# A change to a kernel

A Trainium2 kernel in raw Bass. Each change is traced through the code before it is run; then its result is given, and at the end why.

## The inputs

The reference program's inputs, by name, type and shape:

~~~text
L0_attn_a_x: float32 [16, 256, 128]
L0_attn_a_Wq: float32 [128, 128]
L0_attn_a_bq: float32 [128]
L0_attn_a_Wk: float32 [128, 128]
L0_attn_a_bk: float32 [128]
L0_attn_a_Wv: float32 [128, 128]
L0_attn_a_bv: float32 [128]
L0_attn_a_Wo: float32 [128, 128]
L0_attn_a_bo: float32 [128]
L0_attn_a_rw: float32 [16, 8, 64]
L0_attn_b_Wq: float32 [128, 128]
L0_attn_b_bq: float32 [128]
L0_attn_b_Wk: float32 [128, 128]
L0_attn_b_bk: float32 [128]
L0_attn_b_Wv: float32 [128, 128]
L0_attn_b_bv: float32 [128]
L0_attn_b_Wo: float32 [128, 128]
L0_attn_b_bo: float32 [128]
L0_ffn_wqkv: float32 [2, 128, 1536]
L0_ffn_q_scale: float32 [2, 64]
L0_ffn_k_scale: float32 [2, 64]
L0_ffn_wo: float32 [2, 512, 128]
L0_ffn_ln_g: float32 [2, 128]
L0_ffn_ln_b: float32 [2, 128]
L0_ffn_w1: float32 [2, 128, 682]
L0_ffn_b1: float32 [2, 682]
L0_ffn_w2: float32 [2, 341, 128]
L0_ffn_b2: float32 [2, 128]
~~~

## The kernel

This version passes the check below. Parts that the changes do not touch are left out, as marked.

~~~python
from contextlib import ExitStack, contextmanager
import numpy as np
import concourse.bass as bass
from concourse import mybir
F32 = mybir.dt.float32
F32R = mybir.dt.float32r
BF16 = mybir.dt.bfloat16
ACT = mybir.ActivationFunctionType
ALU = mybir.AluOpType
AX = mybir.AxisListType
P = 128
SEQS, SEQ, DIM = 16, 256, 128
TOK = SEQS * SEQ
PAIR = 2 * SEQ
PAIRS = TOK // PAIR
DEPTH = 2
HEADS, DH, WINDOW = 8, 64, 64
INNER = HEADS * DH
CHUNKS = INNER // P
HID = int(DIM * 4 * 2 / 3)
# ... lines 21 to 26 left out
def rotary_tables():
    half = np.arange(0, DH, 2, dtype=np.float64)
# ... lines 29 to 56 left out
def load_block(nc, K):
    with nc.Block() as block:
        @block.sync
        def _(sp):
            sp.dma_start(K.ident[:], K.d["c_ident"]).then_inc(K.s.const_in, 16)
            sp.dma_start(K.tok[:], K.d["L0_attn_a_x"].rearrange("b (u p) c -> p (b u) c", p=P)).then_inc(K.s.x_in, 16)
            sp.dma_start(K.rot[:], K.d["c_rot"]).then_inc(K.s.const_in, 16)
            sp.dma_start(K.rsum[:, 0, 0, 0:2 * P], K.d["c_mask"]).then_inc(K.s.const_in, 16)
            sp.dma_start(K.mean_w[:], K.d["c_mean"]).then_inc(K.s.const_in, 16)
            sp.dma_start(K.cent_w[:], K.d["c_cent"]).then_inc(K.s.const_in, 16)
            sp.wait_ge(K.s.const_in, 16 * 5)
        @block.gpsimd
        def _(pool):
            for semaphore in K.s.primed:
                pool.sem_inc(semaphore, 1)
            pool.memset(K.eps[:], EPS_LN)
            pool.memset(K.ssb[:], SS_BIAS)
            pool.memset(K.rsb[:], float(20.0 * np.log(2.0)))
        @block.tensor
        def _(pe):
            pe.wait_ge(K.s.const_in, 16 * 5)
            pe.wait_ge(K.s.x_in, 16)
            for j in range(PAIRS):
                if j >= 2:
                    pe.wait_ge(K.s.xt_out, j - 1)
                for q in range(4):
                    mm = pe.transpose(K.proj[j % 2][:, q * P:(q + 1) * P], K.tok[:, 4 * j + q, :], K.ident[:])
                mm.then_inc(K.s.xt_done, 1)
        @block.vector
        def _(dve):
            dve.wait_ge(K.s.const_in, 16 * 5)
            dve.tensor_copy(K.mask[:], K.rsum[:, 0, 0, 0:2 * P])
            dve.tensor_copy(K.identb[:], K.ident[:])
            for j in range(PAIRS):
                dve.wait_ge(K.s.xt_done, j + 1)
                dve.tensor_copy(K.X[:, j * PAIR:(j + 1) * PAIR], K.proj[j % 2][:]).then_inc(K.s.xt_out, 1)
def store_block(nc, K):
    with nc.Block() as block:
        @block.vector
        def _(dve):
            for j in range(PAIRS):
                sl = slice(j * PAIR, (j + 1) * PAIR)
                dve.tensor_tensor(K.X[:, sl], K.X[:, sl], K.Y[:, sl], ALU.add).then_inc(K.s.fin_sum, 1)
            for j in range(PAIRS):
                dve.wait_ge(K.s.fin_t, j + 1)
                dve.tensor_copy(K.tok[:, 4 * j:4 * j + 4, :], K.proj[j % 2][:].rearrange("p (q c) -> p q c", c=P)).then_inc(K.s.fin_out, 1)
        @block.tensor
        def _(pe):
            for j in range(PAIRS):
                pe.wait_ge(K.s.fin_sum, j + 1)
                if j >= 2:
                    pe.wait_ge(K.s.fin_out, j - 1)
                for q in range(4):
                    t0 = j * PAIR + q * P
                    mm = pe.transpose(K.proj[j % 2][:, q * P:(q + 1) * P], K.X[:, t0:t0 + P], K.ident[:])
                mm.then_inc(K.s.fin_t, 1)
        @block.sync
        def _(sp):
            out = K.out.rearrange("b (u p) c -> p (b u) c", p=P)
            for j in range(PAIRS):
                sp.wait_ge(K.s.fin_out, j + 1)
                sp.dma_start(out[:, 4 * j:4 * j + 4, :], K.tok[:, 4 * j:4 * j + 4, :]).then_inc(K.s.stored, 16)
            sp.wait_ge(K.s.stored, 16 * PAIRS)
def norm_block(nc, K, n, add_y=False, shift=False, affine=False, split=False):
    S = K.s
# ... lines 122 to 126 left out
            def _(pool):
                pool.memset(K.lns[:], 0.0)
    with nc.Block() as block:
# ... lines 130 to 151 left out
        def _(pe):
            with pe.Fori(0, HALF_RUN) as i:
                g = n * HALF_RUN + i
                for b in range(2):
                    pe.wait_ge(S.ln_src, 2 * g + b + 1)
                    pe.wait_ge(S.ln_cent, 1 + 2 * g + b)
                    pe.matmul(K.proj[b][:], K.mean_w[:], K.lns[:, b], start=True, stop=True).then_inc(S.ln_mean, 1)
                for b in range(2):
                    pe.wait_ge(S.ln_sq, 2 * g + b + 1)
                    pe.matmul(K.sc[b][:], K.mean_w[:], K.lnq[:, b], start=True, stop=True).then_inc(S.ln_var, 1)
# ... lines 162 to 175 left out
        def _(dve):
            with dve.Fori(0, HALF_RUN) as i:
# ... lines 178 to 185 left out
                for b in range(2):
                    t0 = (i * 2 + b) * PAIR
                    sl = bass.ds(t0, PAIR)
# ... lines 189 to 194 left out
                for b in range(2):
                    if split:
                        t0 = (i * 2 + b) * PAIR
                        sl = bass.ds(t0, PAIR)
# ... lines 199 to 207 left out
    S = K.s
# ... lines 209 to 251 left out
def attention_block(nc, K, n):
    S = K.s
    pt = K.pt
# ... lines 255 to 258 left out
    slot = lambda t: 3 * (t // 2) + 2 * (t % 2)
    with nc.Block() as block:
# ... lines 261 to 283 left out
        def _(pe):
# ... lines 285 to 303 left out
            def scores(i):
# ... lines 305 to 314 left out
                for s in range(2):
                    for w in (1, 0, 3, 2):
                        first = s * SEQ + max(0, w - 1) * WINDOW
                        keys = slice(first, s * SEQ + (w + 1) * WINDOW)
                        rows = slice(s * SEQ + w * WINDOW, s * SEQ + (w + 1) * WINDOW)
                        at = s * SEQ + w // 2 * P
                        for e in range(2):
                            r = slice(e * DH, (e + 1) * DH)
                            mm = pe.matmul(K.sc[e][w % 2 * 64:w % 2 * 64 + 64, at:at + keys.stop - keys.start],
# ... lines 324 to 326 left out
            def turn_probabilities(i):
                for e in range(2):
                    pe.wait_ge(S.f_pn, 2 * TILES * n + 2 * i + e + 1)
                    pe.wait_ge((S.f_tq, S.f_tk)[e], TILES * n + min(i + LEAD, TILES))
                    for k in range(4):
                        mm = pe.transpose(pt[e][:, tokens(k)], K.prob[:, i % 2, e, k], K.ident[:])
                    mm.then_inc(S.f_pt, 1)
            def attend(i):
# ... lines 335 to 343 left out
                for s in range(2):
                    for k, (q0, q1) in enumerate(((0, P), (P, P + 64), (P + 64, SEQ))):
                        for e in range(2):
# ... lines 347 to 349 left out
                            mm = pe.matmul(K.ob[e * DH:(e + 1) * DH, s * SEQ + q0:s * SEQ + q1],
                                           K.v[:, b, 3 * s + k, hc], K.ptb[:, r, e, blk, q], start=True, stop=True)
                mm.then_inc(S.f_pv, 1)
            def turn_tile(i, j, w):
# ... lines 354 to 358 left out
                for c in range(CHUNKS):
                    mm = pe.transpose(pt[w][:, tokens(c)], K.sm[:, j % 2, w, tokens(c)], K.ident[:])
                mm.then_inc((S.f_ttq, S.f_ttk)[w], 1)
            def project(i):
                p, c = divmod(i, 4)
                pe.wait_ge(S.f_ot, TILES * n + i + 1)
                if c == 0 and p >= 1:
                    pe.wait_ge(S.f_y, PAIRS * n + p)
                pe.matmul(K.ss[:], K.wo[:, c], K.ot[:, c], start=(c == 0), stop=(c == CHUNKS - 1)).then_inc(S.f_wo, 1)
# ... lines 368 to 385 left out
        def _(dve):
# ... lines 387 to 408 left out
            def maxima(i):
                for e in range(2):
                    dve.wait_ge(S.f_sc, 2 * TILES * n + 2 * i + e + 1)
                    dve.tensor_reduce(K.nmax[:, e], blocks(K.sc[e][:]), AX.X, ALU.max, negate=True).then_inc(S.f_mx, 1)
# ... lines 413 to 417 left out
            def inverses(i):
                dve.wait_ge(S.f_ex, 2 * TILES * n + 2 * i + 2)
                dve.reciprocal(K.rden[:, i % 2], K.den[:, i % 2]).then_inc(S.f_rd, 1)
# ... lines 421 to 426 left out
            def residual(p):
                sl = slice(p * PAIR, (p + 1) * PAIR)
                dve.wait_ge(S.f_wo, TILES * n + 4 * (p + 1))
                dve.tensor_tensor(K.Y[:, sl], K.ss[:], K.Y[:, sl], ALU.add).then_inc(S.f_y, 1)
# ... lines 431 to 457 left out
        def _(act):
# ... lines 459 to 465 left out
            def exponentials(i):
                r = i % 2
                for e in range(2):
# ... lines 469 to 471 left out
                    for k in range(4):
                        ins = act.activation(K.prob[:, r, e, k], K.sc[e][:, tokens(k)], ACT.Exp,
                                             bias=K.nmax[:, e, k:k + 1], accum_out=K.den[:, r, e, k:k + 1])
# ... lines 475 to 480 left out
            def keep_output(i):
# ... lines 482 to 484 left out
                act.copy(K.ot[:, i % 4], K.ob[:]).then_inc(S.f_ot, 1)
            def keep_values(m):
# ... lines 487 to 490 left out
                act.copy(K.v[:, q % 2, slot(t)], K.ob[:]).then_inc(S.f_ve, 1)
            def inverse_norms(j):
                act.wait_ge(S.f_cl, TILES * n + j + 1)
                act.activation(K.lss[:], K.ssc[:], ACT.Ln, scale=SS_SCALE, bias=K.ssb[:]).then_inc(S.f_ln, 1)
# ... lines 495 to 497 left out
                act.activation(K.rnt[:, j % 2], K.lss[:], ACT.Exp, scale=-0.5, bias=K.rsb[:]).then_inc(S.f_rn, 1)
            def keep_queries(j):
# ... lines 500 to 503 left out
                act.copy(K.qT[:, q % 2, :, tokens(t)], blocks(pt[0][:])).then_inc(S.f_tq, 1)
# ... lines 505 to 521 left out
        def _(pool):
            def normalise(i):
                r = i % 2
                for e in range(2):
                    pool.wait_ge(S.f_rd, TILES * n + i + 1)
                    pool.tensor_tensor(K.prob[:, r, e], K.prob[:, r, e], K.rden[:, r, e].unsqueeze(2).broadcast_to([P, 4, P]),
                                       ALU.mult).then_inc(S.f_pn, 1)
            def sums(j):
                r = j % 2
                for w in range(2):
# ... lines 532 to 534 left out
                    pool.tensor_tensor(K.sm[:, r, w], K.m1[:, r, w], K.m2[:, r, w], ALU.add).then_inc(S.f_sum, 1)
            def scale(j):
                r = j % 2
                for w in (1, 0):
                    pool.wait_ge(S.f_sum, 2 * TILES * n + 2 * j + w + 1)
                    pool.wait_ge(S.f_rn, TILES * n + j + 1)
                    pool.tensor_tensor(heads(K.sm[:, r, w]), heads(K.sm[:, r, w]),
                                       K.rnt[:, r, w * HEADS:(w + 1) * HEADS].unsqueeze(2).broadcast_to([P, HEADS, DH]),
                                       ALU.mult).then_inc(S.f_scl, 1)
            def low_parts(q):
                pool.wait_ge(S.f_hi, PAIRS * n + q + 1)
                pool.tensor_tensor(K.hlo[:, q % 2], K.hs[:, q % 2], K.hhi[:, q % 2].bitcast(F32), ALU.subtract).then_inc(S.f_lo, 1)
# ... lines 547 to 557 left out
def mlp_block(nc, K, n):
    S = K.s
# ... lines 560 to 564 left out
    with nc.Block() as block:
        @block.sync
        def _(sp):
            for k, (p0, p1) in enumerate(SHIFTS):
                c0, c1 = p0 * PAIR, p1 * PAIR
                sp.dma_start(K.shifted[0:64, c0:c1], K.Y[0:64, c0:c1]).then_inc(S.g_h[k], 16)
                sp.dma_start(K.shifted[64:128, c0:c1].rearrange("p (s t) -> p s t", t=SEQ)[:, :, 1:SEQ],
                             K.Y[64:128, c0:c1].rearrange("p (s t) -> p s t", t=SEQ)[:, :, 0:SEQ - 1]).then_inc(S.g_h[k], 16)
        @block.gpsimd
        def _(pool):
            pool.memset(K.shifted[64:128].rearrange("p (s t) -> p s t", t=SEQ)[:, :, 0:1], 0.0).then_inc(S.g_z, 1)
        @block.tensor
        def _(pe):
# ... lines 578 to 591 left out
            def up(x):
# ... lines 593 to 597 left out
                for side in (1, 0):
                    bank = (K.proj if side else K.sc)[x % 2]
# ... lines 600 to 603 left out
                    lo = side * HID + h0
                    pe.matmul(bank[0:hn, :], K.w1_hi[:, lo:lo + hn], K.hhi[:, b], start=True, stop=False)
                    pe.matmul(bank[0:hn, :], K.w1_hi[:, lo:lo + hn], K.hlo[:, b], start=False, stop=False)
                    pe.matmul(bank[0:hn, :], K.w1_lo[:, lo:lo + hn], K.hhi[:, b], start=False, stop=True).then_inc(S.up, 1)
            def down(x):
# ... lines 609 to 616 left out
                pe.matmul(K.ob[:], K.w2[0:hn, m], K.u[0:hn, x % 2], start=(m == 0), stop=(m == NM - 1)).then_inc(S.dn, 1)
# ... lines 618 to 629 left out
        def _(act):
# ... lines 631 to 636 left out
            def inverse_root(p):
                act.wait_ge(S.g_var, PAIRS * n + p + 1)
                act.activation(K.lnl[:, p % 2], var[p % 2][:], ACT.Ln, bias=K.eps[:]).then_inc(S.g_ln, 1)
# ... lines 640 to 642 left out
                act.activation(K.lnr[:, p % 2], K.lnl[:, p % 2], ACT.Exp, scale=-0.5).then_inc(S.g_rs, 1)
            def gelu(x):
# ... lines 645 to 649 left out
                act.activation(K.gl[0:hn, x % 2], K.proj[x % 2][0:hn, :], ACT.Gelu,
                               bias=K.colb[0:hn, 2 * m + 1:2 * m + 2]).then_inc(S.gl, 1)
# ... lines 652 to 660 left out
        def _(dve):
            def normal(p):
                dve.wait_ge(S.g_rs, PAIRS * n + p + 1)
                dve.scalar_tensor_tensor(K.normed[:, pair(p)], cent[p % 4][:], K.colp[:, 0:1], K.lnr[:, p % 2],
                                         ALU.mult, ALU.mult).then_inc(S.g_t, 1)
            def split(p):
# ... lines 667 to 670 left out
                dve.tensor_scalar(K.hhi[:, b], K.normed[:, pair(p)], K.colp[:, 1:2], None, ALU.add).then_inc(S.g_hi, 1)
                dve.wait_ge(S.g_hi, PAIRS * n + p + 1)
                dve.scalar_tensor_tensor(K.hlo[:, b], K.normed[:, pair(p)], K.colp[:, 1:2], K.hhi[:, b].bitcast(F32),
                                         ALU.add, ALU.subtract).then_inc(S.g_lo, 1)
            def gate(x):
# ... lines 676 to 679 left out
                if x >= 2:
                    dve.wait_ge(S.dn, UPS * n + x - 1)
                dve.scalar_tensor_tensor(K.u[0:hn, x % 2], K.sc[x % 2][0:hn, :], K.colb[0:hn, 2 * m:2 * m + 1],
                                         K.gl[0:hn, x % 2], ALU.add, ALU.mult).then_inc(S.u, 1)
            def residual(p):
                dve.wait_ge(S.dn, UPS * n + NM * (p + 1))
                dve.scalar_tensor_tensor(K.Y[:, pair(p)], K.ob[:], K.colp[:, 2:3], K.Y[:, pair(p)], ALU.add, ALU.add).then_inc(S.ff_y, 1)
# ... lines 687 to 701 left out
def linear_attention_block(nc, K, A):
    S = K.s
    d = K.d
    maps = (K.proj[0], K.proj[1], K.sc[0], K.sc[1])
    proj, kvt, num, den = K.pt[0], K.pt[1], K.ob, K.ss
    with nc.Block() as block:
        @block.gpsimd
        def _(pool):
            pool.memset(A.bd[:], 0.0).then_inc(S.a_zero, 1)
            pool.memset(A.k2[:], 0.0)
            pool.memset(A.v[:], 1.0)
            pool.memset(A.eps[:], A_EPS)
        @block.sync
        def _(sp):
# ... lines 716 to 719 left out
            sp.dma_start(A.bv[:], d["L0_attn_a_bv"].partition_broadcast(P)).then_inc(S.a_in, 16)
# ... lines 721 to 725 left out
        def _(dve):
            dve.wait_ge(S.a_in, 16 * (9 + A_HEADS))
            dve.tensor_copy(A.w_hi[:], A.w[:, 0:3]).then_inc(S.a_whi, 1)
            dve.wait_ge(S.a_whi, 1)
            dve.tensor_tensor(A.w_lo[:], A.w[:, 0:3], A.w_hi[:].bitcast(F32), ALU.subtract)
    with nc.Block() as block:
        @block.tensor
        def _(pe):
# ... lines 734 to 737 left out
            def query_key(g, w):
                sl = slice(g * PAIR, (g + 1) * PAIR)
# ... lines 740 to 743 left out
                split_product(proj[:], (A.w_hi[:, w], A.w_lo[:, w]), (K.HI[:, sl], K.LO[:, sl])).then_inc(S.a_q, 1)
            def values(g):
                pe.wait_ge(S.a_qk, 2 * g + 2)
                for t in range(4):
                    ts = slice(g * PAIR + t * P, g * PAIR + (t + 1) * P)
                    mm = split_product(proj[:, t * P:(t + 1) * P], (K.HI[:, ts], K.LO[:, ts]), (A.w_hi[:, 2], A.w_lo[:, 2]))
                mm.then_inc(S.a_q, 1)
# ... lines 751 to 770 left out
            def key_values(g, s):
# ... lines 772 to 776 left out
                for r in range(2):
                    for u in range(2):
                        for c in range(4):
                            m, t, at = 2 * c + r, 2 * s + u, (2 * s + r) * P
                            mm = pe.matmul(kvt[32 * c:32 * c + 32, at:at + P], A.v[:, b, t, m], A.kp[:, t, m * P:(m + 1) * P],
                                           start=(u == 0), stop=(u == 1))
                mm.then_inc(S.a_kv, 1)
            def turn(g):
                pe.wait_ge(S.a_kve, g + 1)
                for x in range(4):
                    mm = pe.transpose(kvt[:, x * P:(x + 1) * P], A.kvs[:, x * P:(x + 1) * P], K.ident[:])
                mm.then_inc(S.a_t, 1)
            def attend(g, s):
# ... lines 790 to 796 left out
                for kind, bank in enumerate((num, den)):
                    for r in range(2):
                        for c in range(4):
                            mm = pe.matmul(bank[32 * c:32 * c + 32, s * SEQ:(s + 1) * SEQ], A.k2[:, s, r, 2 * c + kind],
                                           A.qp[:, b, 2 * c + r, s * SEQ:(s + 1) * SEQ], start=(r == 0), stop=(r == 1))
                mm.then_inc(S.a_o, 1)
            def project(g):
                pe.wait_ge(S.a_on, g + 1)
                pe.matmul(num[:], A.w[:, 3], A.on[:], start=True, stop=True).then_inc(S.a_w, 1)
# ... lines 806 to 808 left out
            for g in range(PAIRS + 1):
                now, after, before = g < PAIRS, g + 1 < PAIRS, g >= 1
# ... lines 811 to 837 left out
        def _(act):
            act.preload_act_table_set("natural_log_exp_and_others")
            def keep(g, w):
                act.wait_ge(S.a_q, 3 * g + w + 1)
                if g >= 2:
                    act.wait_ge((S.a_fq, S.a_fk)[w], 8 * (g - 1))
                act.activation((A.q, A.k)[w][:, g % 2], proj[:], ACT.Identity, bias=A.b[:, w:w + 1]).then_inc(S.a_qk, 1)
# ... lines 845 to 853 left out
            def inverse(g):
                act.wait_ge(S.a_o, 2 * g + 2)
                act.activation(A.lnd[:], den[:], ACT.Ln, bias=A.eps[:]).then_inc(S.a_ln, 1)
# ... lines 857 to 859 left out
                act.activation(A.rd[:], A.lnd[:], ACT.Exp, scale=-1.0).then_inc(S.a_rd, 1)
            keep(0, 0)
            keep(0, 1)
            for g in range(PAIRS + 1):
                now, after, before = g < PAIRS, g + 1 < PAIRS, g >= 1
# ... lines 865 to 878 left out
        def _(pool):
            for g in range(PAIRS):
                for x in range(4):
                    a, jp = divmod(x, 2)
                    for kk in range(2):
                        j = 2 * jp + kk
                        part = A.kp[:, 2 * a:2 * a + 2, j * 256:(j + 1) * 256]
                        pool.wait_ge(S.a_kr, 8 * g + 2 * x + kk + 1)
                        pool.tensor_tensor(part, part, A.eps[:].unsqueeze(2).broadcast_to([P, 2, 256]), ALU.add).then_inc(S.a_ke, 1)
        @block.vector
        def _(dve):
            def keep_values(g):
# ... lines 891 to 893 left out
                dve.tensor_tensor(A.v[:, g % 2, :, :, 0:16], proj[:].rearrange("p (t m d) -> p t m d", t=4, d=16),
                                  A.bv[:].rearrange("p (m d) -> p m d", d=16).unsqueeze(1).broadcast_to([P, 4, A_M, 16]),
                                  ALU.add).then_inc(S.a_v, 1)
            def positive(g, x):
                a, jp = divmod(x, 2)
                for kk in range(2):
# ... lines 900 to 903 left out
                    dve.tensor_scalar(A.qp[:, g % 2, m], maps[2 + kk][:], 0.0, A_EPS, ALU.max, ALU.add).then_inc(S.a_qe, 1)
# ... lines 905 to 907 left out
            def select(g):
# ... lines 909 to 911 left out
                for r in range(2):
                    ins = dve.tensor_tensor(A.k2[:, :, r, :, 16 * r:16 * r + 16],
                                            kvt[:].rearrange("p (s r c d) -> p s r c d", s=2, r=2, d=16)[:, :, r],
                                            A.hm[:].unsqueeze(1).unsqueeze(1).broadcast_to([P, 2, A_M, 16]), ALU.mult)
                ins.then_inc(S.a_k2, 1)
            def divide(g):
# ... lines 918 to 920 left out
                dve.tensor_tensor(A.on[:], num[:], A.rd[:], ALU.mult).then_inc(S.a_on, 1)
            def residual(g):
                sl = slice(g * PAIR, (g + 1) * PAIR)
                dve.wait_ge(S.a_w, g + 1)
                dve.scalar_tensor_tensor(K.X[:, sl], num[:], A.b[:, 2:3], K.X[:, sl], ALU.add, ALU.add).then_inc(S.a_x, 1)
            keep_values(0)
            for g in range(PAIRS + 1):
                now, after, before = g < PAIRS, g + 1 < PAIRS, g >= 1
                if now:
                    positive(g, 0)
                if before:
                    select(g - 1)
                if g >= 2:
                    residual(g - 2)
# ... lines 935 to 937 left out
                    positive(g, 3)
                if after:
                    keep_values(g + 1)
                if before:
                    divide(g - 1)
                if now:
                    keep_key_values(g)
            residual(PAIRS - 1)
B_HEADS, B_G, B_DH = 16, 16, 8
B_T = SEQ // B_HEADS
B_ROWS = 2
# ... lines 949 to 962 stand in the diff
            pool.memset(B.rd[:], 0.0)
            pool.memset(B.ks[:].bitcast(F32), 0.0)
        @block.sync
# ... lines 966 to 1079 stand in the diff
            def spread(q):
                pe.wait_ge(S.b_z, q + 1)
                for ah in range(2):
# ... lines 1083 to 1134 stand in the diff
                                            src.unsqueeze(3).broadcast_to([P, 4, 4, B_T]),
# ... lines 1136 to 1188 stand in the diff
        self.x_in = new("x_in")
        self.xt_done = new("xt_done")
        self.xt_out = new("xt_out")
        self.fin_sum = new("fin_sum")
        self.fin_t = new("fin_t")
        self.fin_out = new("fin_out")
        self.stored = new("stored")
        self.ln_src = new("ln_src")
        self.ln_mean = new("ln_mean")
        self.ln_cent = new("ln_cent")
        self.ln_sq = new("ln_sq")
        self.ln_var = new("ln_var")
        self.ln_log = new("ln_log")
        self.ln_rstd = new("ln_rstd")
        self.ln_nrm = new("ln_nrm")
# ... lines 1204 to 1206 left out
        self.w_hi = new("w_hi")
# ... lines 1208 to 1253 left out
        self.dn = new("dn")
# ... lines 1255 to 1267 left out
        self.a_kve = new("a_kve")
        self.a_t = new("a_t")
        self.a_k2 = new("a_k2")
        self.a_o = new("a_o")
        self.a_ln = new("a_ln")
        self.a_rd = new("a_rd")
        self.a_on = new("a_on")
        self.a_w = new("a_w")
        self.a_x = new("a_x")
        self.b_in = new("b_in")
        self.b_whi = new("b_whi")
        self.b_full = new("b_full")
# ... lines 1280 to 1286 stand in the diff
        self.b_ex = new("b_ex")
        self.b_rd = new("b_rd")
        self.b_rc = new("b_rc")
        self.b_rs = new("b_rs")
        self.b_kh = new("b_kh")
        self.b_tr = new("b_tr")
        self.b_mx = new("b_mx")
        self.b_r = new("b_r")
        self.b_z = new("b_z")
# ... lines 1296 to 1303 stand in the diff
    with ExitStack() as ctx:
        def sb(name, shape, dt=F32):
            return ctx.enter_context(nc.sbuf_tensor(f"ffn{rep}_" + name, shape, dt))
        K.wqkv_hi = sb("wqkv_hi", [P, 3, INNER], F32R)
        K.wqkv_lo = sb("wqkv_lo", [P, 3, INNER], F32R)
        K.w1_hi = sb("w1_hi", [P, 6 * P], F32R)[:, 0:2 * HID]
        K.w1_lo = sb("w1_lo", [P, 6 * P], F32R)[:, 0:2 * HID]
        K.wo = sb("wo", [P, CHUNKS, P])
        K.w2 = sb("w2", [P, 3, P])
        K.colb = sb("colb", [P, 6])
        K.cols = sb("cols", [P, 4, DH])
        K.tab = sb("tab", [P, 2, 4, DH])
        K.hhi = sb("hhi", [P, 2, PAIR], F32R)
        K.hlo = sb("hlo", [P, 2, PAIR], F32R)
        K.v = sb("v", [P, 2, 6, INNER])
        K.ss16 = sb("ss16", [P, 2 * HEADS])
        K.ssc = sb("ssc", [P, 2 * HEADS])
        K.lss = sb("lss", [P, 2 * HEADS])
        K.rnt = sb("rnt", [P, 2, 2 * HEADS])
        K.nmax = sb("nmax", [P, 2, 4])
        K.den = sb("den", [P, 2, 2, 4])
        K.rden = sb("rden", [P, 2, 2, 4])
        K.prob = sb("prob", [P, 2, 2, 4, P])
        K.ptb = sb("ptb", [P, 2, 2, 4, P])
        K.ot = sb("ot", [P, CHUNKS, PAIR])
        K.m1, K.m2, K.sm = K.pa, K.pb, K.rsum
        K.sq, K.hs = K.rn[:, 0], K.rn[:, 1]
        K.qT = sb("qT", [P, 2, CHUNKS, PAIR])
        K.kT = sb("kT", [P, 2, CHUNKS, PAIR])
        K.normed, K.shifted = (x[:].rearrange("p b c t -> p (b c t)") for x in (K.qT, K.kT))
        K.stage = K.v[:].rearrange("p a b c -> p (a b c)")
        K.stage1 = K.ot[:].rearrange("p a b -> p (a b)")[:, 0:2 * HID]
        with nc.Block() as block:
            @block.gpsimd
            def _(pool):
                pool.memset(K.hs, 0.0)
        with nc.Fori(0, DEPTH) as l:
# ... lines 1341 to 1344 left out
def linear_attention(nc, K):
    with ExitStack() as ctx:
        def sb(name, shape, dt=F32):
            return ctx.enter_context(nc.sbuf_tensor("linear_" + name, shape, dt))
        A = Bag()
# ... lines 1350 to 1352 left out
        A.bv = sb("bv", [P, P])
        A.hm = sb("hm", [P, 16])
        A.bd = sb("bd", [P, 4 * A_F])
        A.w_hi = sb("w_hi", [P, 3, P], F32R)
        A.w_lo = sb("w_lo", [P, 3, P], F32R)
# ... lines 1358 to 1365 left out
        A.rd = sb("rd", [P, PAIR])
        A.on = sb("on", [P, PAIR])
        linear_attention_block(nc, K, A)
def column_attention(nc, K):
    with ExitStack() as ctx:
        def sb(name, shape, dt=F32):
            return ctx.enter_context(nc.sbuf_tensor("column_" + name, shape, dt))
        B = Bag()
        B.w = sb("w", [P, 4, P])
        B.b = sb("b", [P, 4])
        B.bs = sb("bs", [P, 2])
        B.w_hi = sb("w_hi", [P, 3, P], F32R)
        B.w_lo = sb("w_lo", [P, 3, P], F32R)
        B.full = sb("full", [P, 2, PAIR])
        B.hi = sb("hi", [P, 2, PAIR], F32R)
        B.lo = sb("lo", [P, 2, PAIR], F32R)
        B.qs = sb("qs", [P, 2, B_G, B_RUN], F32R)
        B.ks = sb("ks", [P, 2, B_G, B_RUN], F32R)
        B.kh = sb("kh", [P, 2, B_RUN // B_T, SEQ], F32R)
        B.E = sb("E", [P, 8, 2, SEQ])
        B.nm = sb("nm", [P, 8, 2])
        B.dn = sb("dn", [P, 8, 2])
        B.rd = sb("rd", [P, 4, 4, 2, 4])
        B.r = sb("r", [P, SEQ])
# ... lines 1390 to 1397 stand in the diff
    with nc.sbuf_tensor(stage + "_HI", [P, TOK], F32R) as K.HI, nc.sbuf_tensor(stage + "_LO", [P, TOK], F32R) as K.LO:
        yield
def build(nc, d, out):
    with ExitStack() as ctx:
        K = Bag()
        K.d, K.out = d, out
        K.s = Semaphores(lambda name: ctx.enter_context(nc.semaphore(name)))
        def sb(name, shape, dt=F32):
            return ctx.enter_context(nc.sbuf_tensor(name, shape, dt))
        def ps(name):
            return ctx.enter_context(nc.psum_tensor(name, [P, 512], F32))
        K.X = sb("X", [P, TOK])
        K.Y = sb("Y", [P, TOK])
        K.tok = K.Y[:].rearrange("p (j c) -> p j c", c=P)
        K.ident = sb("ident", [P, P])
        K.identb = sb("identb", [P, P], BF16)
        K.rot = sb("rot", [P, 2, 4, DH])
        K.mask = sb("mask", [P, 2 * P], BF16)
        K.mean_w = sb("mean_w", [P, P])
        K.cent_w = sb("cent_w", [P, P])
        K.eps = sb("eps", [P, 1])
        K.ssb = sb("ssb", [P, 1])
        K.rsb = sb("rsb", [P, 1])
        K.colp = sb("colp", [P, 3])
        K.rn = sb("rn", [P, 2, 2, PAIR])
        K.pa = sb("pa", [P, 2, 2, PAIR])
        K.pb = sb("pb", [P, 2, 2, PAIR])
        K.rsum = sb("rsum", [P, 2, 2, PAIR])
        K.lns, K.lnd, K.lnq, K.lnl, K.lnr, K.lnf, K.lng = (
            K.pa[:, 0], K.pa[:, 1], K.pb[:, 0], K.pb[:, 1], K.rsum[:, 0], K.rsum[:, 1], K.rn[:, 0])
        K.gl = K.pa[:, 0]
        K.u = K.pa[:, 1]
        K.proj = [ps("proj0"), ps("proj1")]
        K.sc = [ps("sc0"), ps("sc1")]
        K.pt = [ps("pt0"), ps("pt1")]
        K.ss, K.ob = ps("ss"), ps("ob")
# ... lines 1434 to 1447 left out
OUT_SHAPE = (SEQS, SEQ, DIM)
def kernel(**inputs):
# ... lines 1450 to 1453 left out
    d = {k: nc.dram_tensor(k, a.shape, mybir.dt.from_np(a.dtype), kind="ExternalInput").ap() for k, a in arrays.items()}
    out = nc.dram_tensor("out", OUT_SHAPE, F32, kind="ExternalOutput").ap()
# ... lines 1456 to 1458 left out
~~~

## The check

Each version is built for the chip and then run in the instruction-level simulator with its race detector on. The run must end, and the outputs must be finite and agree with the reference within bounds. A version can fail by a data race, a semaphore race, a deadlock, NaN or inf, wrong values, a read of memory that it has not written, or a refusal by the build. The simulator fills memory that was never written with NaN and refuses most reads of bytes that still belong to an earlier tile.

## Change 1, to the kernel above

~~~diff
--- before.py
+++ after.py
@@ -949,14 +949,16 @@
 B_RUN = SEQ // B_ROWS
 B_STEP = P // B_ROWS
 B_PER = 4 // B_ROWS
-B_ORDER = (0, 2, 1, 3)
-B_LOADS = 16 * 8 * B_ROWS
+B_HALVES = ((0, 2), (1, 3))
+B_WRITES = 16 * 4 * 4
+B_LOADS = 16 * 8
 B_SCALE = float(np.float32(1.0 / np.sqrt(DIM)))
 def column_attention_block(nc, K, B):
     S = K.s
     d = K.d
     score_banks = (K.proj[0], K.proj[1], K.sc[0], K.sc[1])
     row_banks = (K.ss, K.pt[1])
+    written, loaded = (S.b_out0, S.b_out1), (S.b_ld0, S.b_ld1)
     with nc.Block() as block:
         @block.gpsimd
         def _(pool):
@@ -966,114 +968,122 @@
         def _(sp):
             for k, name in enumerate(("Wq", "Wk", "Wv", "Wo")):
                 sp.dma_start(B.w[:, k], d["L0_attn_b_" + name]).then_inc(S.b_in, 16)
-            for k, name in enumerate(("bq", "bk", "bv", "bo")):
-                sp.dma_start(B.b[:, k:k + 1], d["L0_attn_b_" + name].rearrange("(p o) -> p o", o=1)).then_inc(S.b_in, 16)
+            for k, name in enumerate(("bq", "bk")):
+                for x in range(B_DH):
+                    sp.dma_start(B.b[x * B_G:(x + 1) * B_G, k:k + 1],
+                                 d["L0_attn_b_" + name].rearrange("(g x o) -> x g o", x=B_DH, o=1)[x], allow_slow_non_contiguous=True).then_inc(S.b_in, 16)
+            for k, name in enumerate(("bv", "bo")):
+                sp.dma_start(B.b[:, 2 + k:3 + k], d["L0_attn_b_" + name].rearrange("(p o) -> p o", o=1)).then_inc(S.b_in, 16)
             sp.dma_start(B.sel[:], d["c_sel"]).then_inc(S.b_in, 16)
             sp.dma_start(B.dm[:], d["c_dm"]).then_inc(S.b_in, 16)
         @block.vector
         def _(dve):
-            dve.wait_ge(S.b_in, 16 * 10)
-            dve.tensor_copy(B.w_hi[:], B.w[:, 0:3]).then_inc(S.b_whi, 1)
+            dve.wait_ge(S.b_in, 16 * 24)
+            by_x = lambda w: w.rearrange("p j (x g) -> p j x g", g=B_G)
+            by_g = lambda w: w.rearrange("p j (g x) -> p j x g", x=B_DH)
+            dve.tensor_copy(by_x(B.w_hi[:, 0:2]), by_g(B.w[:, 0:2])).then_inc(S.b_whi, 1)
+            dve.tensor_copy(B.w_hi[:, 2], B.w[:, 2]).then_inc(S.b_whi, 1)
             dve.tensor_scalar(B.bs[:], B.b[:, 0:2], B_SCALE, None, ALU.mult)
-            dve.wait_ge(S.b_whi, 1)
-            dve.tensor_tensor(B.w_lo[:], B.w[:, 0:3], B.w_hi[:].bitcast(F32), ALU.subtract)
-    with nc.Block() as block:
-        @block.tensor
-        def _(pe):
-            with pe.Fori(0, PAIRS) as g:
-                sl = bass.ds(g * PAIR, PAIR)
-                for j in range(3):
-                    bank = (K.proj[0], K.proj[1], K.sc[0])[j]
-                    pe.wait_ge(S.b_full, 1 + 3 * g + j)
-                    pe.matmul(bank[:], B.w_hi[:, j], K.HI[:, sl], start=True, stop=False)
-                    pe.matmul(bank[:], B.w_hi[:, j], K.LO[:, sl], start=False, stop=False)
-                    pe.matmul(bank[:], B.w_lo[:, j], K.HI[:, sl], start=False, stop=True).then_inc(S.b_proj, 1)
-        @block.vector
-        def _(dve):
-            with dve.Fori(0, PAIRS) as g:
-                sl = bass.ds(g * PAIR, PAIR)
-                for j in range(2):
-                    dve.wait_ge(S.b_proj, 3 * g + j + 1)
-                    dve.wait_ge(S.b_lo, 1 + 2 * g + j)
-                    dve.tensor_scalar(B.full[:, j], K.proj[j][:], B_SCALE, B.bs[:, j:j + 1], ALU.mult, ALU.add).then_inc(S.b_full, 1)
-                dve.wait_ge(S.b_proj, 3 * g + 3)
-                dve.tensor_scalar(K.Y[:, sl], K.sc[0][:], B.b[:, 2:3], None, ALU.add).then_inc(S.b_full, 1)
-        @block.scalar
-        def _(act):
-            with act.Fori(0, PAIRS) as g:
-                for j in range(2):
-                    act.wait_ge(S.b_full, 1 + 3 * g + j + 1)
-                    act.wait_ge(S.b_out, 1 + 64 * g)
-                    act.copy(B.hi[:, j], B.full[:, j]).then_inc(S.b_hi, 1)
-        @block.gpsimd
-        def _(pool):
-            with pool.Fori(0, PAIRS) as g:
-                for j in range(2):
-                    pool.wait_ge(S.b_hi, 2 * g + j + 1)
-                    pool.tensor_tensor(B.lo[:, j], B.full[:, j], B.hi[:, j].bitcast(F32), ALU.subtract).then_inc(S.b_lo, 1)
-        @block.sync
-        def _(sp):
-            with sp.Fori(0, PAIRS) as g:
-                sl = bass.ds(g * PAIR, PAIR)
-                for j in range(2):
-                    sp.wait_ge(S.b_lo, 1 + 2 * g + j + 1)
-                    sp.dma_start(B.scr[2 * j, :, sl], B.hi[:, j].bitcast(F32)).then_inc(S.b_out, 16)
-                    sp.dma_start(B.scr[2 * j + 1, :, sl], B.lo[:, j].bitcast(F32)).then_inc(S.b_out, 16)
-            sp.wait_ge(S.b_out, 1 + 64 * PAIRS)
+            dve.wait_ge(S.b_whi, 2)
+            dve.tensor_tensor(by_x(B.w_lo[:, 0:2]), by_g(B.w[:, 0:2]), by_x(B.w_hi[:, 0:2].bitcast(F32)), ALU.subtract)
+            dve.tensor_tensor(B.w_lo[:, 2], B.w[:, 2], B.w_hi[:, 2].bitcast(F32), ALU.subtract)
+    bank = lambda g, j: score_banks[j] if g == 0 else K.ob
     with nc.Block() as block:
         @block.sync
         def _(sp):
-            def load(q, s, landed):
+            def write(g):
+                for j in range(2):
+                    sp.wait_ge(S.b_lo, 2 * g + j + 1)
+                    for k, half in enumerate((B.hi, B.lo)):
+                        for u in range(4):
+                            s, r = divmod(u, 2)
+                            sp.dma_start(B.scr[2 * j + k, 2 * g + s, r].rearrange("x g t -> (x g) t"),
+                                         half[:, j, u * B_RUN:(u + 1) * B_RUN].bitcast(F32)).then_inc(written[g % 2], 16)
+            def load(q):
+                g, s = q // 2, q % 2
+                sp.wait_ge(written[g % 2], B_WRITES * (g // 2 + 1))
+                if q >= 2:
+                    sp.wait_ge(S.b_sc, 16 * (q - 2) + 16)
                 for r in range(B_ROWS):
-                    toks = bass.ds(q * SEQ + r * B_RUN, B_RUN)
-                    for c in range(4):
-                        rows = slice(r * B_STEP + c * B_DH, r * B_STEP + (c + 1) * B_DH)
-                        for dst, part in ((B.qs[rows, s], c % 2), (B.ks[rows, s], 2 + c // 2)):
-                            sp.dma_start(dst.bitcast(F32), B.scr[part, :, toks].rearrange(
-                                "(g x) t -> x g t", x=B_DH)).then_inc(landed, 16)
-            load(0, 0, S.b_ld0)
-            load(1, 1, S.b_ld1)
-            with sp.Fori(0, PAIRS - 1) as i:
-                for s in range(2):
-                    q = 2 * i + s
-                    sp.wait_ge(S.b_sc, 1 + 16 * q + 16)
-                    load(q + 2, s, (S.b_ld0, S.b_ld1)[s])
+                    for c in range(2):
+                        for part, dst in ((c, (c, c + 2)), (2 + c, (2 * c, 2 * c + 1))):
+                            tile = B.qs if part < 2 else B.ks
+                            for e in dst:
+                                rows = slice(r * B_STEP + e * B_DH, r * B_STEP + (e + 1) * B_DH)
+                                sp.dma_start(tile[rows, s].bitcast(F32), B.scr[part, q, r]).then_inc(loaded[s], 16)
+            write(0)
+            load(0)
+            load(1)
+            write(1)
+            for i in range(PAIRS - 1):
+                load(2 * i + 2)
+                if i + 2 < PAIRS:
+                    write(i + 2)
+                load(2 * i + 3)
         @block.gpsimd
         def _(pool):
-            for q in range(SEQS):
+            def parts(g):
+                for j in range(2):
+                    pool.wait_ge(S.b_full, 3 * g + j + 1)
+                    if g >= 1:
+                        pool.wait_ge(written[(g - 1) % 2], B_WRITES * ((g - 1) // 2 + 1))
+                    pool.tensor_copy(B.hi[:, j], B.full[:, j]).then_inc(S.b_hi, 1)
+                    pool.wait_ge(S.b_hi, 2 * g + j + 1)
+                    pool.tensor_tensor(B.lo[:, j], B.full[:, j], B.hi[:, j].bitcast(F32), ALU.subtract).then_inc(S.b_lo, 1)
+            def reorder(q):
                 s = q % 2
-                pool.wait_ge((S.b_ld0, S.b_ld1)[s], B_LOADS * (q // 2 + 1))
-                pool.wait_ge(S.b_sc, 1 + 16 * max(q - 1, 0))
+                pool.wait_ge(loaded[s], B_LOADS * (q // 2 + 1))
+                if q >= 2:
+                    pool.wait_ge(S.b_sc, 16 * (q - 2) + 16)
                 pool.tensor_copy(B.kh[:, s].rearrange("p a (g t) -> p a g t", t=B_T),
                                  B.ks[:, s].rearrange("p g (a t) -> p a g t", t=B_T)).then_inc(S.b_kh, 1)
+            parts(0)
+            parts(1)
+            reorder(0)
+            reorder(1)
+            for i in range(PAIRS - 1):
+                if i + 2 < PAIRS:
+                    parts(i + 2)
+                reorder(2 * i + 2)
+                reorder(2 * i + 3)
         @block.tensor
         def _(pe):
-            def row_sums(q, s, G):
-                pe.wait_ge(S.b_rd, 4 * q + G + 1)
-                if G == 0 and not (isinstance(q, int) and q == 0):
-                    pe.wait_ge(S.b_rc, q)
-                bank = row_banks[s]
+            def product(g, j):
+                sl = slice(g * PAIR, (g + 1) * PAIR)
+                if 3 * g + j > 3:
+                    pe.wait_ge(S.b_full, 3 * g + j)
+                pe.matmul(bank(g, j)[:], B.w_hi[:, j], K.HI[:, sl], start=True, stop=False)
+                pe.matmul(bank(g, j)[:], B.w_hi[:, j], K.LO[:, sl], start=False, stop=False)
+                pe.matmul(bank(g, j)[:], B.w_lo[:, j], K.HI[:, sl], start=False, stop=True).then_inc(S.b_proj, 1)
+            def scores(q, G, h):
+                if G == 0 and h == 0:
+                    pe.wait_ge(loaded[q % 2], B_LOADS * (q // 2 + 1))
+                    pe.wait_ge(S.b_kh, q + 1)
+                    if q == 0:
+                        pe.wait_ge(S.b_full, 3)
+                for n, c in enumerate(B_HALVES[h]):
+                    r, at = c // B_PER, c % B_PER * 4 + G
+                    rows = slice(r * B_STEP, r * B_STEP + 4 * B_DH)
+                    if q or G:
+                        pe.wait_ge(S.b_ex, 32 * q + 8 * G + 4 * h + 2 * n - 6)
+                    for bt in range(2):
+                        mm = pe.matmul(score_banks[c][:, bt * SEQ:(bt + 1) * SEQ],
+                                       B.kh[rows, q % 2, at, bt * P:(bt + 1) * P],
+                                       B.qs[rows, q % 2, :, at * B_T:(at + 1) * B_T], start=True, stop=True)
+                    mm.then_inc(S.b_sc, 1)
+            def row_sums(q, G, h):
+                pe.wait_ge(S.b_rd, 8 * q + 2 * G + h + 1)
+                if G == 0 and h == 0 and q >= 2:
+                    pe.wait_ge(S.b_rc, q - 1)
                 for bt in range(2):
-                    for c in B_ORDER:
-                        mm = pe.matmul(bank[32 * c:32 * c + 4, 0:SEQ], B.rd[:, G, c, bt], B.E[:, 4 * (G % 2) + c, bt],
+                    for c in B_HALVES[h]:
+                        mm = pe.matmul(row_banks[q % 2][32 * c:32 * c + 4, 0:SEQ], B.rd[:, G, c, bt], B.E[:, 4 * (G % 2) + c, bt],
                                        start=(G == 0 and bt == 0), stop=(G == 3 and bt == 1))
                 mm.then_inc(S.b_rs, 1)
-            def scores(q, s, half, G):
-                if G == 0:
-                    pe.wait_ge((S.b_ld0, S.b_ld1)[s], B_LOADS * (half + 1))
-                    pe.wait_ge(S.b_kh, q + 1)
-                for n, c in enumerate(B_ORDER):
-                    r, at = c // B_PER, c % B_PER * 4 + G
-                    rows = slice(r * B_STEP, r * B_STEP + 4 * B_DH)
-                    pe.wait_ge(S.b_ex, 8 + 32 * q + 8 * G + 2 * n - 6)
-                    for bt in range(2):
-                        mm = pe.matmul(score_banks[c][:, bt * SEQ:(bt + 1) * SEQ],
-                                       B.kh[rows, s, at, bt * P:(bt + 1) * P],
-                                       B.qs[rows, s, :, at * B_T:(at + 1) * B_T], start=True, stop=True)
-                    mm.then_inc(S.b_sc, 1)
             def turn(q):
-                pe.wait_ge(S.b_rc, 1 + q + 1)
-                pe.wait_ge(S.b_o, 1 + q)
+                pe.wait_ge(S.b_rc, q + 1)
+                if q >= 1:
+                    pe.wait_ge(S.b_x, q)
                 for ah in range(2):
                     mm = pe.transpose(K.pt[0][:, ah * P:(ah + 1) * P], B.r[:, ah * P:(ah + 1) * P], K.ident[:])
                 mm.then_inc(S.b_tr, 1)
@@ -1083,52 +1093,63 @@
                     mm = pe.matmul(K.pt[0][:, SEQ:2 * SEQ], B.sel[:, ah], B.z[:, ah], start=(ah == 0), stop=(ah == 1))
                 mm.then_inc(S.b_r, 1)
             def project(q):
-                pe.wait_ge(S.b_o, 1 + q + 1)
-                pe.wait_ge(S.b_x, 1 + q)
-                pe.matmul(K.ob[:, 0:SEQ], B.w[:, 3], B.o, start=True, stop=True).then_inc(S.b_wo, 1)
-            def sequence(q, s, half, after):
-                scores(q, s, half, 0)
-                if after:
-                    row_sums(q - 1, 1 - s, 3)
-                scores(q, s, half, 1)
-                row_sums(q, s, 0)
-                if after:
-                    turn(q - 1)
-                scores(q, s, half, 2)
-                row_sums(q, s, 1)
-                if after:
-                    spread(q - 1)
-                scores(q, s, half, 3)
-                row_sums(q, s, 2)
-                if after:
-                    project(q - 1)
-            sequence(0, 0, 0, False)
-            with pe.Fori(0, PAIRS - 1) as i:
-                for s in (1, 0):
-                    sequence(2 * i + 2 - s, s, i + 1 - s, True)
-            sequence(SEQS - 1, 1, PAIRS - 1, True)
-            row_sums(SEQS - 1, 1, 3)
+                pe.wait_ge(S.b_o, q + 1)
+                pe.matmul(K.pt[0][:, 0:SEQ], B.w[:, 3], B.o[:], start=True, stop=True).then_inc(S.b_wo, 1)
+            for g in range(2):
+                for j in range(3):
+                    product(g, j)
+            for q in range(SEQS):
+                for G in range(4):
+                    before = (q, G - 1) if G else (q - 1, 3)
+                    scores(q, G, 0)
+                    if before[0] >= 0:
+                        row_sums(*before, 0)
+                    scores(q, G, 1)
+                    g = (q + 3) // 2
+                    if 2 <= g < PAIRS:
+                        if q % 2 and G <= 1:
+                            product(g, G)
+                        if q % 2 == 0 and G == 0:
+                            product(g, 2)
+                    if q >= 1 and G >= 1:
+                        (turn, spread, project)[G - 1](q - 1)
+                    if before[0] >= 0:
+                        row_sums(*before, 1)
+            row_sums(SEQS - 1, 3, 0)
+            row_sums(SEQS - 1, 3, 1)
             turn(SEQS - 1)
             spread(SEQS - 1)
             project(SEQS - 1)
         @block.vector
         def _(dve):
-            def maxima(q, G):
-                for n, c in enumerate(B_ORDER):
-                    dve.wait_ge(S.b_sc, 1 + 16 * q + 4 * G + n + 1)
+            def keep(g, j):
+                dve.wait_ge(S.b_proj, 3 * g + j + 1)
+                if j == 2:
+                    dve.tensor_scalar(K.Y[:, g * PAIR:(g + 1) * PAIR], bank(g, j)[:], B.b[:, 2:3], None, ALU.add).then_inc(S.b_full, 1)
+                    return
+                if g >= 1:
+                    dve.wait_ge(S.b_lo, 2 * (g - 1) + j + 1)
+                dve.tensor_scalar(B.full[:, j], bank(g, j)[:], B_SCALE, B.bs[:, j:j + 1], ALU.mult, ALU.add).then_inc(S.b_full, 1)
+            def maxima(q, G, h):
+                for n, c in enumerate(B_HALVES[h]):
+                    dve.wait_ge(S.b_sc, 16 * q + 4 * G + 2 * h + n + 1)
                     dve.tensor_reduce(B.nm[:, 4 * (G % 2) + c], score_banks[c][:].rearrange("p (b a) -> p b a", b=2),
                                       AX.X, ALU.max, negate=True).then_inc(S.b_mx, 1)
-            def inverses(q, G):
-                dve.wait_ge(S.b_ex, 8 + 32 * q + 8 * G + 8)
-                dve.wait_ge(S.b_rs, 1 + 4 * q + G)
-                dve.reciprocal(B.rd[:, G, :, :, G], B.dn[:, 4 * (G % 2):4 * (G % 2) + 4]).then_inc(S.b_rd, 1)
-            def take(q, s):
-                dve.wait_ge(S.b_rs, 2 + 4 * q + 4)
-                dve.wait_ge(S.b_tr, 1 + q)
-                dve.tensor_copy(B.r[:], row_banks[s][:, 0:SEQ]).then_inc(S.b_rc, 1)
+            def inverses(q, G, h):
+                dve.wait_ge(S.b_ex, 32 * q + 8 * G + 4 * h + 4)
+                if q >= 1:
+                    dve.wait_ge(S.b_rs, 8 * (q - 1) + 2 * G + h + 1)
+                k = 4 * (G % 2) + h
+                dve.reciprocal(B.rd[:, G, h:4:2, :, G], B.dn[:, k:k + 3:2]).then_inc(S.b_rd, 1)
+            def take(q):
+                dve.wait_ge(S.b_rs, 8 * q + 8)
+                if q >= 1:
+                    dve.wait_ge(S.b_tr, q)
+                dve.tensor_copy(B.r[:], row_banks[q % 2][:, 0:SEQ]).then_inc(S.b_rc, 1)
             def widen(q):
-                dve.wait_ge(S.b_tr, 1 + q + 1)
-                dve.wait_ge(S.b_r, 1 + q)
+                dve.wait_ge(S.b_tr, q + 1)
+                if q >= 1:
+                    dve.wait_ge(S.b_r, q)
                 for ah in range(2):
                     src = K.pt[0][:, ah * P:(ah + 1) * P].rearrange("p (c k) -> p c k", k=32)[:, :, 0:4]
                     ins = dve.tensor_tensor(B.z[:, ah].rearrange("p (c k t) -> p c k t", c=4, k=4),
@@ -1136,53 +1157,53 @@
                                             B.dm[:].unsqueeze(1).unsqueeze(1).broadcast_to([P, 4, 4, B_T]), ALU.mult)
                 ins.then_inc(S.b_z, 1)
             def weigh(q):
-                dve.wait_ge(S.b_r, 1 + q + 1)
-                dve.wait_ge(S.b_wo, 1 + q)
-                dve.tensor_tensor(B.o, K.pt[0][:, SEQ:2 * SEQ], K.Y[:, bass.ds(q * SEQ, SEQ)], ALU.mult).then_inc(S.b_o, 1)
+                dve.wait_ge(S.b_r, q + 1)
+                dve.wait_ge(S.b_full, 3 * (q // 2) + 3)
+                if q >= 1:
+                    dve.wait_ge(S.b_wo, q)
+                dve.tensor_tensor(B.o[:], K.pt[0][:, SEQ:2 * SEQ], K.Y[:, q * SEQ:(q + 1) * SEQ], ALU.mult).then_inc(S.b_o, 1)
             def residual(q):
-                sl = bass.ds(q * SEQ, SEQ)
-                dve.wait_ge(S.b_wo, 1 + q + 1)
-                dve.scalar_tensor_tensor(K.X[:, sl], K.ob[:, 0:SEQ], B.b[:, 3:4], K.X[:, sl], ALU.add, ALU.add).then_inc(S.b_x, 1)
-            def sequence(q, s, after):
-                maxima(q, 0)
-                if after:
-                    inverses(q - 1, 3)
-                maxima(q, 1)
-                inverses(q, 0)
-                if after:
-                    take(q - 1, 1 - s)
-                maxima(q, 2)
-                inverses(q, 1)
-                if after:
-                    widen(q - 1)
-                maxima(q, 3)
-                inverses(q, 2)
-                if after:
-                    weigh(q - 1)
-                    residual(q - 1)
-            sequence(0, 0, False)
-            with dve.Fori(0, PAIRS - 1) as i:
-                for s in (1, 0):
-                    sequence(2 * i + 2 - s, s, True)
-            sequence(SEQS - 1, 1, True)
-            inverses(SEQS - 1, 3)
-            take(SEQS - 1, 1)
+                sl = slice(q * SEQ, (q + 1) * SEQ)
+                dve.wait_ge(S.b_wo, q + 1)
+                dve.scalar_tensor_tensor(K.X[:, sl], K.pt[0][:, 0:SEQ], B.b[:, 3:4], K.X[:, sl], ALU.add, ALU.add).then_inc(S.b_x, 1)
+            for g in range(2):
+                for j in range(3):
+                    keep(g, j)
+            for q in range(SEQS):
+                for G in range(4):
+                    before = (q, G - 1) if G else (q - 1, 3)
+                    for h in range(2):
+                        if before[0] >= 0:
+                            inverses(*before, h)
+                        maxima(q, G, h)
+                    if q >= 1:
+                        (take, widen, weigh, residual)[G](q - 1)
+                    g = (q + 3) // 2
+                    if 2 <= g < PAIRS:
+                        if q % 2 and G <= 1:
+                            keep(g, G)
+                        if q % 2 == 0 and G == 0:
+                            keep(g, 2)
+            inverses(SEQS - 1, 3, 0)
+            inverses(SEQS - 1, 3, 1)
+            take(SEQS - 1)
             widen(SEQS - 1)
             weigh(SEQS - 1)
             residual(SEQS - 1)
         @block.scalar
         def _(act):
             act.preload_act_table_set("exp_and_others")
-            with act.Fori(0, SEQS) as q:
+            for q in range(SEQS):
                 for G in range(4):
-                    for n, c in enumerate(B_ORDER):
-                        slot = 4 * (G % 2) + c
-                        act.wait_ge(S.b_mx, 16 * q + 4 * G + n + 1)
-                        if n == 0:
-                            act.wait_ge(S.b_rs, 1 + 4 * q + G)
-                        for bt in range(2):
-                            act.activation(B.E[:, slot, bt], score_banks[c][:, bt * SEQ:(bt + 1) * SEQ], ACT.Exp,
-                                           bias=B.nm[:, slot, bt:bt + 1], accum_out=B.dn[:, slot, bt:bt + 1]).then_inc(S.b_ex, 1)
+                    for h in range(2):
+                        for n, c in enumerate(B_HALVES[h]):
+                            slot = 4 * (G % 2) + c
+                            act.wait_ge(S.b_mx, 16 * q + 4 * G + 2 * h + n + 1)
+                            if n == 0 and (q or G >= 2):
+                                act.wait_ge(S.b_rs, 8 * q + 2 * G + h - 3)
+                            for bt in range(2):
+                                act.activation(B.E[:, slot, bt], score_banks[c][:, bt * SEQ:(bt + 1) * SEQ], ACT.Exp,
+                                               bias=B.nm[:, slot, bt:bt + 1], accum_out=B.dn[:, slot, bt:bt + 1]).then_inc(S.b_ex, 1)
 class Semaphores:
     def __init__(self, new):
         self.const_in = new("const_in")
@@ -1280,7 +1301,8 @@
         self.b_proj = new("b_proj")
         self.b_lo = new("b_lo")
         self.b_hi = new("b_hi")
-        self.b_out = new("b_out")
+        self.b_out0 = new("b_out0")
+        self.b_out1 = new("b_out1")
         self.b_ld0 = new("b_ld0")
         self.b_ld1 = new("b_ld1")
         self.b_sc = new("b_sc")
@@ -1296,8 +1318,7 @@
         self.b_o = new("b_o")
         self.b_wo = new("b_wo")
         self.b_x = new("b_x")
-        self.primed = (self.ln_cent, self.ln_nrm, self.b_full, self.b_lo, self.b_out, self.b_sc, self.b_rc,
-                       self.b_tr, self.b_wo, self.b_x, self.b_r, self.b_o, self.b_rs, self.b_rs) + 8 * (self.b_ex,)
+        self.primed = (self.ln_cent, self.ln_nrm)
 class Bag:
     pass
 def ffn(nc, K, rep):
@@ -1390,8 +1411,8 @@
         B.z = sb("z", [P, 2, SEQ])
         B.sel = sb("sel", [P, 2, P])
         B.dm = sb("dm", [P, B_T])
-        B.o = B.full[:, 0, 0:SEQ]
-        B.scr = nc.dram_tensor("qk_parts", [4, P, TOK], F32, kind="Internal").ap()
+        B.o = sb("o", [P, SEQ])
+        B.scr = nc.dram_tensor("qk_parts", [4, SEQS, B_ROWS, B_DH, B_G, B_RUN], F32, kind="Internal").ap()
         column_attention_block(nc, K, B)
 @contextmanager
 def split_parts(nc, K, stage):
~~~

### Trace

1. The diff, hunk by hunk.
- Constants: `B_ORDER` becomes `B_HALVES`; `B_WRITES = 16 * 4 * 4` is new; `B_LOADS` goes from `16 * 8 * B_ROWS` to `16 * 8`. `written` and `loaded` name semaphore pairs.
- Setup: the q/k biases and weights are permuted from (g x) to (x g); `b_in` target is 24 DMAs; `b_whi` target is 2.
- The projection block is merged with the score block: `bank(g, j)`, `write`, `load`, `parts`, `reorder`, `product`, `keep`.
- Scores, row sums, maxima, inverses and exponentials run per half h; loops are unrolled.
- `project` writes `K.pt[0][:, 0:SEQ]`; `K.ob` now carries projections for g >= 1.
- `b_out` becomes `b_out0`, `b_out1`; priming of the b semaphores goes.
- `B.o` gets its own tile; `B.scr` is [4, 16, 2, 8, 16, 128].

2. Setup counts. Four weights, 2 * 8 bias pieces, two more biases, sel and dm: 4 + 16 + 2 + 2 = 24, which matches `16 * 24`. Each bias piece is [16, 1] on both sides. `by_x` and `by_g` both give [P, 2, 8, 16]. Two copies raise `b_whi` to 2, and the wait asks for 2 before `w_lo` reads `w_hi`. The bias permutation uses the same x-major order. This closes.

3. Space. The only new SBUF tile is `B.o`, 1 KiB per partition. Growth is small.

4. Writes to DRAM. `write(g)` issues 2 (j) * 2 (hi, lo) * 4 (u) = 16 DMAs of 16, so 256; `B_WRITES` = 256. For g=0, `written[0]` reaches 256; for g=2, 512, and `load(4)` waits 256 * (2 // 2 + 1) = 512. Could write(2) mix with write(0) on `written[0]`? SP passes `load(0)`, which waits for 256, before write(2). For `written[1]`, `load(2)` waits for write(1) before write(3). Both streams wait only on full totals. For u=3, s=1 and r=1: columns 384 to 511 go to `scr[.., 2g+1, 1]`, and (x g) has 128 rows. This closes.

5. Reuse of hi, lo and full. `parts(1)` waits `written[0]` >= 256 before overwriting `B.hi`. `keep(1, j)` waits `b_lo` >= j + 1 before overwriting `B.full[:, j]`. Pool reads its own `B.hi` only after `b_hi`. Ordered.

6. Loads. Count the DMAs of `load(q)`:
`for r in range(B_ROWS)` gives 2; `for c in range(2)` gives 2; the two tuples `((c, (c, c + 2)), (2 + c, (2 * c, 2 * c + 1)))` give 2; `for e in dst` gives 2. That is 16 DMAs, each [8, 16, 128], each `.then_inc(loaded[s], 16)`. The total is 256 per sequence, while `B_LOADS` is 128. The former code also issued 2 * 4 * 2 = 16 DMAs and its constant was 16 * 8 * 2 = 256. So is the new constant half of what is issued?

7. Check that no other line makes up the difference. Destination rows: r=0 has e at 0, 8, 16, 24 for qs and the same for ks; r=1 starts at 64. That is 8 pieces per tile, 16 in all, none skipped, and every piece raises the same semaphore. `reorder(0)` waits `B_LOADS * (0 // 2 + 1)` = 128. `scores(0, 0, 0)` waits `loaded[0]` >= 128 and `b_kh` >= 1. At 128 only half of the 256 increments have arrived, and nothing in the code says which. The Trainium skill's DMA page states that completion is not FIFO per issuing engine and that an intermediate value does not tell which bytes have landed. Different sets of increments from the 16 outstanding DMAs can therefore meet this wait.

8. Follow the values. First trip: at 128, Pool's `tensor_copy` reads all of `B.ks[:, 0]` (it needs the r=1 pieces, rows 64 to 95, issued last). PE reads `B.qs[rows, 0]` under the same bound. Next use of slot 0, q=2: the threshold is 256, which load(0) alone supplies, so `reorder(2)` may go before load(2) has landed anything. Last even sequence, q=14: the threshold is 1024 of an issued 2048. No bound covers the data it guards. The ambiguous wait comes first, then the unordered read against the DMA writes. The finding stands.

9. Could the loads be ordered by another edge? `b_kh` is raised by Pool after the same short wait. `b_sc` flows from PE to SP, which protects reuse, not arrival. SP never waits on `loaded`. No edge carries completion.

10. Projection banks. g=0 uses proj0, proj1, sc0; `scores(0, 0, 0)` waits `b_full` >= 3, so these are drained. g=1, j=0 takes an idle `K.ob`; j=1 waits `b_full` >= 4. At q=1, `product(2, 0)` waits 6, supplied by keep(1, 2). At q=2, `product(2, 2)` waits 8, supplied by keep(2, 1). Ordered.

11. Deadlock. Pool's `parts(2)` needs `b_full` 7 and 8, from DVE at q=1, G=0 and 1; these need only sequences 0 and 1. SP's write(2) follows load(2), which needs `b_sc` 16. load(4) needs write(2). No cycle appears; the last product is g=7 at q=11 and 12.

12. Half counts. `scores` waits `b_ex` 32q + 8G + 4h + 2n - 6: for q=0, G=1, h=0, n=0 it is 2, the two activations on bank 0 in G=0. ACT at G=2, h=0 waits `b_rs` >= 1, row_sums(0, 0, 0), before reusing E. At q=1, G=0, h=0 it waits 8 - 3 = 5, row_sums(0, 2, 0). `inverses` at q=1 waits `b_rs` 2G + h + 1, the previous reader of that `rd` piece. `dn[:, k:k + 3:2]` takes slots k and k + 2, matching `h:4:2`. Row sums of the halves lie in distinct quadrants, so each `start` clears only its own.

13. `K.pt[0]`: turn(q) waits `b_x` >= q, so residual has drained the bank. project(q) waits `b_o` q + 1, after weigh has read it. `B.o` reuse waits `b_wo`. The primed increments removed go with waits whose leading 1 was also removed; `b_ex` and `b_rs` offsets agree by step 12. These close.

14. Weighing. One fault: `B_LOADS` is 128 against 256 issued. It is met at the first wait on `loaded[0]`. It has two faces: a wait that any half of sixteen outstanding increments can satisfy, and after it a read of `B.ks` or `B.qs` beside unfinished DMA writes. The wait precedes the read, so the semaphore race is forecast first; a data-race report on `B.ks` is the nearest alternative. Wrong values would only follow from these.

Verdict before the run: it fails with a semaphore race (chance of passing: 4 in 100).

### Result

The version failed with a semaphore race.

~~~text
SemaphoreRace: Pool (I-9921) waits for semaphore $201 b_ld0 >= 128, which can be met by SP (I-9489) (incremented it to 16), SP (I-9490) (incremented it to 32), SP (I-9491) (incremented it to 48), SP (I-9492) (incremented it to 64), SP (I-9493) (incremented it to 80), SP (I-9494) (incremented it to 96), SP (I-9495) (incremented it to 112), SP (I-9496) (incremented it to 128) and also by SP (I-9494) (incremented it to 96), SP (I-9495) (incremented it to 112), SP (I-9496) (incremented it to 128), SP (I-9497) (incremented it to 144), SP (I-9498) (incremented it to 160), SP (I-9499) (incremented it to 176), SP (I-9500) (incremented it to 192), SP (I-9501) (incremented it to 208): on hardware the wait may pass after either.
~~~

## Trying a fix

Step 6 found this: `B_LOADS` is 128, but `load` issues 16 DMAs, 256 increments per sequence. Pool's wait for `b_ld0` >= 128 can be met by I-9489 to I-9496, or by I-9494 to I-9501. The constant must count all sixteen; PE's wait shares it.

~~~diff
--- before.py
+++ after.py
@@ -952,5 +952,5 @@
 B_HALVES = ((0, 2), (1, 3))
 B_WRITES = 16 * 4 * 4
-B_LOADS = 16 * 8
+B_LOADS = 16 * 8 * B_ROWS
 B_SCALE = float(np.float32(1.0 / np.sqrt(DIM)))
 def column_attention_block(nc, K, B):
~~~

With 256 per use of a slot, both `reorder` and `scores` wait for every issued load. The next load of that slot waits for `b_sc`, behind both waits, so no later increment can stand in. `B_WRITES` already equals its 16 DMAs, and nothing new is allocated. The remaining risk is a fault that the early stop hid in the reordered weights, half counts, shared `K.ob` or unrolled schedule; recounting those found none. Chance of passing: 88 in 100.

The patched version passed the check.

The pass confirms that 256 is the count both waits on `loaded` needed, and that no second fault shows in the simulator; the patched version was not run on a chip. The patch cures the fault. Pool's `tensor_copy` reads only `B.ks`, so with 256 it also waits for the `B.qs` loads, as it did before the change; on the one semaphore that both tiles share, no smaller count proves that `B.ks` has landed. It gives up only the halved constant. Raising the threshold at both waits, in `reorder` and `scores`, would do the same.

## Why change 1 failed

The deciding rule is on the DMA page of the Trainium skill: only the full count says that data has landed, and an intermediate value names no bytes. Before the change, the full total in `B_LOADS` = `16 * 8 * B_ROWS` protected these reads. On a chip, `tensor_copy` of `B.ks[:, s]` could read rows that have not arrived, and PE could do so with `B.qs`. Wrong values on a chip: not run.

The trace in hindsight. The forecast was right. Step 6 decided it with its count of the DMAs, and step 7 ruled out skipped pieces and tied the short wait to the rule on completion. Step 8's later thresholds recount correctly: 256 at q=2, and 1024 of 2048 issued at q=14.

The result settles the order left open in step 14: the semaphore race was reported, not a data race on `B.ks`. With the constant alone changed, the patched version passed. That agrees with the closures of steps 2, 4, 5 and 10 to 13, as far as the simulator tests them.

To carry over. When a change rewrites a loop that issues DMAs on a shared semaphore, multiply out the loops and compare the total with the constant its waits use. If the threshold is below the total of the increments that can be outstanding at the wait, and the others are ordered neither after the wait nor after the ones it counts, it does not tell which transfers have landed.
